# A change to a kernel

A Trainium2 kernel in raw Bass. Each change is traced through the code before it is run; then its result is given, and at the end why.

## The inputs

From the reference program:

~~~python
kernel_name = 'mk_prb_d4_jaxref_r8_c8f0d7'
~~~

The reference program's inputs, by name, type and shape:

~~~text
L0_attn_hidden_states: float32 [4, 1024, 256]
L0_attn_w_qkv: float32 [768, 256]
L0_attn_b_qkv: float32 [768]
L0_ffn_Wsh_up: float32 [2, 256, 128]
L0_ffn_Wsh_down: float32 [2, 128, 256]
L0_ffn_Wrt_up: float32 [16, 256, 128]
L0_ffn_Wrt_down: float32 [16, 128, 256]
L0_ffn_W_router: float32 [256, 16]
L1_attn_wq: float32 [256, 256]
L1_attn_wk: float32 [256, 256]
L1_attn_wv: float32 [256, 256]
L1_attn_wo: float32 [256, 256]
L1_attn_lq1: float32 [32]
L1_attn_lk1: float32 [32]
L1_attn_lq2: float32 [32]
L1_attn_lk2: float32 [32]
L1_ffn_gate_cp: float32 [2033]
L1_ffn_up_cp: float32 [2033]
L1_ffn_down_cp: float32 [2033]
L2_attn_norm1_w: float32 [256]
L2_attn_norm1_b: float32 [256]
L2_attn_norm2_w: float32 [256]
L2_attn_norm2_b: float32 [256]
L2_attn_time_decay: float32 [256]
L2_attn_time_faaaa: float32 [256]
L2_attn_Wr: float32 [256, 256]
L2_attn_Wk: float32 [256, 256]
L2_attn_Wv: float32 [256, 256]
L2_attn_Wo: float32 [256, 256]
L2_attn_time_mix_r: float32 [1, 1, 256]
L2_attn_time_mix_k: float32 [1, 1, 256]
L2_attn_time_mix_v: float32 [1, 1, 256]
L2_attn_Wcr: float32 [256, 256]
L2_attn_Wck: float32 [256, 768]
L2_attn_Wcv: float32 [768, 256]
L2_attn_cm_mix: float32 [1, 1, 256]
L2_ffn_w_gate_up: float32 [2048, 256]
L2_ffn_w_proj: float32 [256, 1024]
L3_attn_w_qkv: float32 [768, 256]
L3_attn_b_qkv: float32 [768]
L3_attn_w_out: float32 [256, 256]
L3_attn_b_out: float32 [256]
L3_ffn_gate_w: float32 [8, 256]
L3_ffn_w_up: float32 [704, 256]
L3_ffn_w_gate: float32 [704, 256]
L3_ffn_w_down: float32 [256, 704]
L3_ffn_up_A: float32 [8, 16, 256]
L3_ffn_up_B: float32 [8, 704, 16]
L3_ffn_gate_A: float32 [8, 16, 256]
L3_ffn_gate_B: float32 [8, 704, 16]
L3_ffn_down_A: float32 [8, 16, 704]
L3_ffn_down_B: float32 [8, 256, 16]
~~~

## The kernel

This version passes the check below. Parts that the changes do not touch are left out, as marked.

~~~python
import concourse.bass as bass
from concourse import mybir
from contextlib import ExitStack, contextmanager
import numpy as np
F32 = mybir.dt.float32
F16 = mybir.dt.float16
BF16 = mybir.dt.bfloat16
F32R = mybir.dt.float32r
U32 = mybir.dt.uint32
ALU = mybir.AluOpType
ACT = mybir.ActivationFunctionType
AX = mybir.AxisListType
RMAX = bass.bass_isa.ReduceOp.max
# ... lines 14 to 19 stand in the diff
NC = S // CH
TC = CH // P
HD = 16
NM = 16
LN_EPS = 1e-5
RMS_EPS = 1.1920929e-07
NEG = -1.0e30
# ... lines 27 to 29 left out
F2 = 768
H3, E3, R3 = 704, 8, 16
M3 = -(-H3 // P)
# ... lines 33 to 40 stand in the diff
@contextmanager
def stage(nc, *names, pool=False):
    with ExitStack() as ctx:
        sems = [ctx.enter_context(nc.semaphore(n)) for n in names]
# ... lines 45 to 51 left out
        self.engine, self.sem, self.count = engine, sem, 0
# ... lines 53 to 63 left out
def sum_place(m, batch, t):
    if batch is None:
        return m.acc[:, t, :]
    return m.x[:, bass.ds(batch * NT + t, 1), :].rearrange("p a c -> p (a c)")
class Arena:
    def __init__(self, tensor, start=0):
        self.tensor, self.at = tensor, start
    def take(self, *dims, dtype=F32):
        n = int(np.prod(dims))
        words = n if dtype in (F32, F32R, U32) else -(-n // 2)
        ap = self.tensor[:, self.at:self.at + words]
        self.at += words
        assert self.at <= self.tensor.shape[1], self.at
        return view(ap if dtype == ap.dtype else ap.bitcast(dtype), *dims)
def rows(dram, p=P):
    return dram.rearrange("(k p) n -> p k n", p=p)
def setup_constants(nc, m, io):
    with stage(nc, "cleared", "selected", "psum_cleared", "tables_in", pool=True) as (block, cleared, selected, psum_cleared, tables_in):
# ... lines 82 to 98 stand in the diff
        def _(dve):
            dve.memset(m.ps[:, :, :], 0.0).then_inc(psum_cleared, 1)
            dve.wait_ge(selected, 1)
            dve.tensor_copy(m.ident_h[:, :], m.ident[:, :])
            dve.tensor_copy(m.ident_b[:, :], m.ident[:, :])
# ... lines 104 to 112 left out
def load_weights(nc, pairs, later=(), later_in=None):
    with stage(nc, "weights_in") as (block, weights_in):
        @block.sync
        def _(sp):
# ... lines 117 to 120 left out
            sp.wait_ge(weights_in, 16 * len(pairs))
# ... lines 122 to 127 left out
class Normalisation:
    SEMAPHORES = ("src_in", "stats", "std_in", "std_done", "rstd_in", "normed", "tile_turned", "pair_stored")
# ... lines 130 to 132 left out
        self.after = after
# ... lines 134 to 170 left out
    def scalar(self, act):
# ... lines 172 to 178 left out
        for i in range(NT // 2):
            act.wait_ge(self.turned, 2 * (i + 1))
            cols = slice(2 * i * P, 2 * (i + 1) * P)
# ... lines 182 to 201 left out
def normalise_twice(nc, m, f, batch, scale_w, scale_b):
    n = len(Normalisation.SEMAPHORES)
    seconds = [f"second_{name}" for name in Normalisation.SEMAPHORES]
    with stage(nc, *Normalisation.SEMAPHORES, *seconds, pool=True) as (block, *sems):
        first = Normalisation(m, m.acc, f.xn, m.xn_t, sems[:n], xload=batch)
        second = Normalisation(m, f.xn, f.n, f.h_t[:, :, 1:S + 1], sems[n:], scale_w=scale_w, scale_b=scale_b,
# ... lines 208 to 223 left out
def attention_operands(nc, m, a, src, batch, out_bias, wqkv, bias, table, rms, heads, vd):
    gh = 2 * NM
    behind = 1 if rms else 0
    lag = 2 + behind
# ... lines 228 to 231 left out
    half = HD // 2
# ... lines 233 to 239 left out
    with stage(nc, *names, *Normalisation.SEMAPHORES, pool=True) as (block, proj, taken, steps, pool_done, rotated, hi, stacked, turned, stored,
# ... lines 241 to 275 left out
            def take(t):
                qk = a.qk[:, t % 3, :]
                v_out = a.v[:, t, :, 0:vd]
                dve.wait_ge(proj, t + 1)
                if t >= 3:
                    dve.wait_ge(stacked, 2 * (t - 2))
                psv = m.ps[:, 2 * (t % 2) + 1, 0:D].rearrange("p (h c) -> p h c", h=heads)
                if bias is not None:
                    dve.tensor_tensor(qk, m.ps[:, 2 * (t % 2), :], bias[:, 0:512], ALU.add).then_inc(taken, 1)
                    dve.tensor_tensor(v_out, psv, bias[:, 512:768].rearrange("p (h c) -> p h c", h=heads),
                                      ALU.add).then_inc(taken, 1)
                else:
                    dve.tensor_copy(qk, m.ps[:, 2 * (t % 2), :]).then_inc(taken, 1)
                    dve.tensor_copy(v_out, psv).then_inc(taken, 1)
# ... lines 290 to 320 left out
        def _(act):
# ... lines 322 to 335 left out
            def high(t):
                qk3 = a.qk[:, t % 3, :].rearrange("p (h c) -> p h c", c=HD)
                act.wait_ge(rotated, t + 1)
                if t == 0:
                    act.wait_ge(cleared, 3)
                act.activation(slots(a.qs, t % 2)[:, :, 0:2, :],
                               qk3[:, 0:NM, :].unsqueeze(2).broadcast_to([P, NM, 2, HD]), ACT.Copy).then_inc(hi, 1)
# ... lines 343 to 356 left out
        def _(pool):
            pool.memset(a.qs[:, :, :].bitcast(F32), 0.0).then_inc(cleared, 1)
            pool.memset(a.ks[:, :, :].bitcast(F32), 0.0).then_inc(cleared, 1)
            pool.wait_ge(cleared, 2)
            pool.memset(a.ks[:, :, :].rearrange("p b (h c) -> p b h c", c=64)[:, :, :, M_ROW:M_ROW + 2],
                        1.0).then_inc(cleared, 1)
            pool.memset(a.v[:, :, :, vd:vd + 1], 1.0)
            for t in range(NT):
# ... lines 365 to 367 left out
                pool.tensor_tensor(qs4[:, :, 2, :], qk3[:, 0:NM, :], qs4[:, :, 0, :], ALU.subtract).then_inc(stacked, 1)
                pool.tensor_tensor(ks4[:, :, 1, :], qk3[:, NM:2 * NM, :], ks4[:, :, 0, :],
                                   ALU.subtract).then_inc(stacked, 1)
class MaximumPass:
    SEMAPHORES = ("score_pair_in", "score_pair_out", "max_steps", "max_split", "max_rows_set_0", "max_rows_set_1")
    def __init__(self, m, a, sems):
        self.m, self.a, self.maps = m, a, 4
        self.pair_in, self.pair_out, self.steps, self.split_done, *self.rows_set = sems
        self.step_count = 0
        self.items, self.done = [], {}
        for g in range(NM // self.maps):
            i = 0
            for j in range(self.maps // 2):
                for qt in range(NT):
                    for c in range(qt // TC + 1):
                        self.items.append(("pair", g, j, qt, c))
                        i += 1
                        if i == 4 and g:
                            self.items.append(("turn", g - 1))
# ... lines 387 to 398 stand in the diff
    def pair_banks(self, n):
        return self.m.ps[:, self.banks[n]:self.banks[n] + 2, :]
    def tensor_item(self, pe, n):
        m, a = self.m, self.a
        out = self.pair_banks(n)
        if self.items[n][0] == "turn":
            g = self.items[n][1]
            pe.wait_ge(self.split_done, g + 1)
        before = [i for i in range(n) if self.banks[i] == self.banks[n]]
# ... lines 408 to 415 left out
        _, g, j, qt, c = self.items[n]
        w = min(CH, (qt + 1) * P - c * CH)
# ... lines 418 to 428 stand in the diff
    def step(self, dve, instruction):
        self.step_count += 1
        instruction.then_inc(self.steps, 1)
        dve.wait_ge(self.steps, self.step_count)
    def tensor_share(self, pe, key):
        for n in self.share.get(key, ()):
            self.tensor_item(pe, n)
    def vector_share(self, dve, key):
        for n in self.share.get(key, ()):
            self.vector_item(dve, n)
    def vector_start(self, dve):
        self.step(dve, dve.memset(self.a.mp[:, :, :, :], NEG))
    def vector_item(self, dve, n):
        a, out = self.a, self.pair_banks(n)
        dve.wait_ge(self.pair_in, n + 1)
        if self.items[n][0] == "turn":
            g = self.items[n][1]
            if g >= 2:
                dve.wait_ge(self.rows_set[g % 2], 16 * self.maps * (g // 2))
# ... lines 448 to 452 left out
        dve.reduce_max(a.mp[:, 2 * j:2 * j + 2, qt, c], out[:, :, 0:w], AX.X).then_inc(self.pair_out, 1)
# ... lines 454 to 459 left out
    def sync_rows(self, sp):
        for n, item in enumerate(self.items):
            if item[0] == "turn":
                g = item[1]
                sp.wait_ge(self.pair_out, n + 1)
                for h in range(self.maps):
                    r0 = M_ROW + 64 * (h % 2)
                    sp.dma_start(self.a.q[r0:r0 + 2, (g * self.maps + h) // 2, :],
                                 self.a.mrow[2 * h:2 * h + 2, g % 2, :]).then_inc(self.rows_set[g % 2], 16)
        for rows_set in self.rows_set:
            sp.wait_ge(rows_set, 16 * NM // 2)
def attention(nc, m, a, maps, width):
# ... lines 472 to 478 stand in the diff
        if v // pairs % NT < TC:
            slots += [(v, 0), (v, 1)]
        else:
            slots += [(v, None)]
    first_slot.append(len(slots))
    def place(v):
        n, j = divmod(v, pairs)
        g, kt = divmod(n, NT)
# ... lines 487 to 489 left out
    with stage(nc, "scored", "exped", "masked", "summed", "evac") as (block, scored, exped, masked, summed, evac):
        @block.tensor
        def _(pe):
            def score(v):
                g, kt, pair = place(v)
                s = first_slot[v]
                end = first_slot[v + 1]
                if end > 3:
                    pe.wait_ge(exped, end - 3)
                for c in range(kt // TC, NC):
                    q0 = max(kt * P, c * CH)
                    for odd in range(2):
                        half = slice(64 * odd, 64 * odd + 64)
                        b = bank(s + odd) + c if kt < TC else bank(s) + odd
                        last = pe.matmul(m.ps[:, b, q0 - c * CH:CH], a.k[half, pair, kt * P:(kt + 1) * P],
# ... lines 505 to 514 stand in the diff
                    for hh in range(maps):
                        h = g * maps + hh
                        p = a.p[:, (maps * n + hh) % ring, q0:(c + 1) * CH]
                        vh = h * a.v.shape[2] // NM
# ... lines 519 to 532 stand in the diff
                act.wait_ge(summed, NT * g + TC * (c + 1))
                act.activation(a.o[:, g, c * CH:(c + 1) * CH], m.ps[:, c, :], ACT.Copy).then_inc(evac, 1)
            for s, (v, odd) in enumerate(slots):
                g, kt, pair = place(v)
                act.wait_ge(scored, s + 1)
                if v >= ring // 2:
                    act.wait_ge(summed, (v - ring // 2) // pairs + 1)
# ... lines 540 to 554 left out
        def _(dve):
            keep = m.tri[:, :].unsqueeze(1).broadcast_to([P, 2, P])
            for v in range(n_pair):
                g, kt, pair = place(v)
                dve.wait_ge(exped, first_slot[v + 1])
                diag = a.p[:, 2 * v % ring:2 * v % ring + 2, kt * P:(kt + 1) * P]
                dve.tensor_tensor(diag, diag, keep, ALU.min).then_inc(masked, 1)
def attention_finish(nc, m, a, maps, width, wout, out_scale, batch=None, stored=None):
    groups = NM // maps
    banks = groups * P // CH
    with stage(nc, "turned", "steps", "given", "y_turned", "y_stored", "projected", "added") as \
            (block, turned, steps, given, y_turned, y_stored, projected, added):
        if stored is not None:
# ... lines 568 to 570 left out
            def _(sp):
                for t in range(0, NT, TC):
                    sp.wait_ge(added, t + TC)
                    tiles = bass.ds(batch * NT + t, TC)
                    sp.dma_start(by_batch[:, tiles, :], m.x[:, tiles, :]).then_inc(out_stored, 16)
        @block.tensor
        def _(pe):
# ... lines 578 to 584 left out
            def project(t):
                pe.wait_ge(y_stored, t + 1)
                if t >= 1:
                    pe.wait_ge(added, t)
# ... lines 589 to 617 left out
            def add(t):
                dve.wait_ge(projected, t + 1)
                dve.scalar_tensor_tensor(sum_place(m, batch, t), m.ps[:, 7, 0:D], out_scale, sum_so_far(m, batch, t),
                                         ALU.mult, ALU.add).then_inc(added, 1)
# ... lines 622 to 663 left out
def attention_memory(m, ar, heads, vd, groups, ring):
    a = Memory()
    a.o = Arena(ar.tensor, ar.at).take(groups, S)
    ar.take(S)
    key_place = ar.at
    a.qk_t = ar.take(NM // 2, 2, S, dtype=F16)
    a.q, a.k = a.qk_t[:, :, 0, :], a.qk_t[:, :, 1, :]
    a.v = ar.take(NT, heads, vd + 1)
    a.mp = ar.take(4, NT, 2)
    a.mf = ar.take(4, NT)
    a.mt = ar.take(2, NT, 8, dtype=F16)
    a.mrow = ar.take(2, S, dtype=F16)
    base = ar.at
    a.free = base
    a.p = ar.take(ring, S)
    pre = Arena(ar.tensor, base)
    a.qk = pre.take(3, 512)
    a.t1 = pre.take(2, 512)
    a.t2 = pre.take(2, 512)
    a.qs = pre.take(2, NM * 64, dtype=F16)
    a.ks = pre.take(2, NM * 64, dtype=F16)
    post = Arena(ar.tensor, base)
    a.y = post.take(2, D)
    a.yt = post.take(2, D)
    a.z = post.take(D)
    pre = Arena(ar.tensor, key_place)
    a.xn = pre.take(NT, D)
    a.x_in = pre.take(NT, D)
    return a
# ... lines 693 to 696 left out
    ar = Arena(data)
    f.inter = ar.take(3, CH)
    f.gate = ar.take(2, CH)
    ar = Arena(parts)
# ... lines 701 to 703 left out
def gated_ffn(nc, m, f, wg, wu, wd, rms, batch):
    ni = F1 // P
    units = NC * ni
    with stage(nc, "x_high", "x_low", "upped", "silued", "gated", "high", "low", "square_even", "square_odd", "summed",
# ... lines 708 to 737 left out
            def down(c):
                pe.wait_ge(low, ni * (c + 1))
                if rms and c < NC - 1:
                    sum_squares(c)
                for j in range(TC):
                    if rms and c == NC - 1 and j == 2:
                        pe.wait_ge(gated, units)
                        sum_squares(c)
                    t = c * TC + j
                    if j % 2 == 0:
                        if c >= 1:
                            pe.wait_ge(added, t - TC + 2)
                        if rms and j == 2 and c < NC - 1:
                            pe.wait_ge(ms_in, c + 1)
                    terms = [(i, q) for i in range(ni) for q in products]
                    for i, (wp, hp) in terms:
                        last = pe.matmul(m.ps[:, 6 + j // 2, (j % 2) * D:(j % 2 + 1) * D],
                                         f.h[:, hp, c % 2, i, j * P:(j + 1) * P], wd[wp][:, i, :],
                                         start=(i, (wp, hp)) == terms[0], stop=(i, (wp, hp)) == terms[-1])
                    if j % 2 == 1:
                        last.then_inc(downed, 1)
# ... lines 759 to 792 left out
        def _(dve):
            step = Steps(dve, steps)
            def split_x(c):
                for k in range(KD):
                    dve.wait_ge(x_high, KD * c + k + 1)
                    cols = slice(c * CH, (c + 1) * CH)
# ... lines 799 to 805 left out
            def mean_squares(c):
                cols = slice(c * TC, (c + 1) * TC)
# ... lines 808 to 811 left out
            def add(c):
                for j in range(TC):
                    t = c * TC + j
                    dve.wait_ge(downed, t // 2 + 1)
                    out = m.ps[:, 6 + j // 2, (j % 2) * D:(j % 2 + 1) * D]
                    if rms:
                        dve.scalar_tensor_tensor(sum_place(m, batch, t), out, inv[:, t:t + 1], m.acc[:, t, :],
                                                 ALU.mult, ALU.add).then_inc(added, 1)
                    else:
                        dve.tensor_tensor(sum_place(m, batch, t), out, m.acc[:, t, :], ALU.add).then_inc(added, 1)
# ... lines 822 to 849 left out
        if rms:
            @block.gpsimd
            def _(pool):
                for n in range(units):
# ... lines 854 to 864 left out
                    if i >= 1:
                        if i >= 2:
                            pool.wait_ge(summed, adds(n - 1))
                        pool.tensor_tensor(f.acc[:, c, :], f.acc[:, c, :], f.sq[:, n % 2, :], ALU.add).then_inc(summed, 1)
class Routing:
    SEMAPHORES = ("logits", "route_steps", "shifted", "exped")
# ... lines 871 to 894 left out
        step = self.step
# ... lines 896 to 918 left out
def experts(nc, m, f, a, w_router, wup, wdown, weights):
    ne = E_SH + E_RT
    units = NC * ne
    n_max = len(MaximumPass.SEMAPHORES)
    with stage(nc, "upped", "gelued", "downed", "added", *MaximumPass.SEMAPHORES, *Routing.SEMAPHORES) as \
# ... lines 924 to 935 stand in the diff
        def _(pe):
            def down(n, j):
                c, e = divmod(n, ne)
                if j == 0:
                    pe.wait_ge(gelued, n + 1)
                u = n * TC + j
                if j % 2 == 0 and n >= 1:
                    pe.wait_ge(added, u - TC + 2)
                last = pe.matmul(product(n, j), f.mid[:, n % 3, j * P:(j + 1) * P], wdown[:, e, :],
                                 start=True, stop=True)
                if j % 2 == 1:
                    last.then_inc(downed, 1)
            routing.tensor(pe)
            pe.wait_ge(*weights)
            for n in range(units + 1):
                if n < units:
                    c, e = divmod(n, ne)
                    if n == 1:
                        pe.wait_ge(routing.shifted, 1)
                    if n >= 2:
                        pe.wait_ge(gelued, n - 1)
# ... lines 957 to 967 stand in the diff
        def _(act):
            for n in range(units):
                act.wait_ge(upped, n + 1)
                if n >= 3:
                    act.wait_ge(downed, TC // 2 * (n - 2))
# ... lines 973 to 976 left out
        def _(dve):
            def add(n, j):
                c, e = divmod(n, ne)
                u = n * TC + j
                t = c * TC + j
                dve.wait_ge(downed, u // 2 + 1)
                if e >= 1:
                    dve.wait_ge(added, u - TC + 1)
                out = product(n, j)
                if e < E_SH:
                    dve.tensor_tensor(m.acc[:, t, :], out, m.acc[:, t, :], ALU.add).then_inc(added, 1)
                else:
                    dve.scalar_tensor_tensor(m.acc[:, t, :], out, f.gate_w[:, t, e - E_SH:e - E_SH + 1],
                                             m.acc[:, t, :], ALU.mult, ALU.add).then_inc(added, 1)
            mp.vector_start(dve)
            routing.vector(dve, 0)
# ... lines 993 to 1002 stand in the diff
        def _(sp):
            mp.sync_rows(sp)
def spline_weights(nc, m, f, io, wg, wu, wd):
    nt = F1 // P
    with stage(nc, "windows_in", "basis_in_0", "basis_in_1", "formed", "steps", "turned", "stored", "split",
# ... lines 1008 to 1012 left out
        tiles = [("gu", t) for t in range(nt)] + [("d", t) for t in range(nt)]
        units = []
# ... lines 1015 to 1218 left out
def channel_mix(nc, m, f, w):
    nf = F2 // P
    with stage(nc, "mixed", "steps", "upped", "squared", "gate_in", "gated", "downed", "scaled", "added") as \
            (block, mixed, steps, upped, squared, gate_in, gated, downed, scaled, added):
        @block.tensor
        def _(pe):
            def down(c):
                for j in range(TC):
                    t = c * TC + j
                    if t >= 2:
                        pe.wait_ge(gated, t - 1)
                    for k in range(KD):
                        last = pe.matmul(m.ps[:, 4 + t % 2, 0:D], f.mix[:, 0, k, t * P:(t + 1) * P], w.wcr[:, k, :],
                                         start=(k == 0), stop=(k == KD - 1))
                    last.then_inc(gate_in, 1)
                    pe.wait_ge(squared, nf * (c + 1))
                    if t >= 2:
                        pe.wait_ge(scaled, t - 1)
                    for i in range(nf):
                        last = pe.matmul(m.ps[:, 6 + t % 2, 0:D], f.kc[:, c, i, j * P:(j + 1) * P], w.wcv[:, i, :],
                                         start=(i == 0), stop=(i == nf - 1))
                    last.then_inc(downed, 1)
# ... lines 1241 to 1341 left out
                    dve.tensor_copy(f.wx[:, r, t, :], f.tw[:, t, r:r + 1].broadcast_to([P, P])).then_inc(spread, 1)
def lora_experts(nc, m, f, w, a, batch, weights):
    with stage(nc, "low_in", "low_read", "low_made", "firsts", "seconds", "silued", "gated", "weighted", "mixed",
# ... lines 1345 to 1448 stand in the diff
        @block.vector
        def _(dve):
# ... lines 1451 to 1528 stand in the diff
            mp.sync_rows(sp)
def program(nc, io, out):
    with ExitStack() as ctx:
        def sb(name, shape, dt=F32):
            return ctx.enter_context(nc.sbuf_tensor(name, shape, dt))
        m = Memory()
        m.ps = ctx.enter_context(nc.psum_tensor("ps", [P, 8, CH], F32))
        m.x = sb("x_all", [P, B * NT, D])
# ... lines 1537 to 1544 stand in the diff
        m.cos = sb("cos", [P, 2, NT, HD])
        m.sin = sb("sin", [P, 2, NT, HD])
        m.small = sb("small", [P, 8 * NM])
        m.norm = sb("norm", [P, 2, 11 * NT])
        m.lam = sb("lam", [P, 1])
# ... lines 1550 to 1562 left out
        with place("arena0", ARENA) as arena:
# ... lines 1564 to 1572 left out
                    (wdown, io.w_down0.rearrange("e p n -> p e n")),
                    *[(m.x[:, i * NT:(i + 1) * NT, :], rows(io.x[i])) for i in range(1, B)]]
# ... lines 1575 to 1581 stand in the diff
            f.gate_w = ar.take(NT, E_RT)
            f.top = ar.take(NT, 8)
# ... lines 1584 to 1591 left out
        fixed, split = 2 * NT * D + 3 * KD * D + KD * D + 4 * NM * HD, 6 * KD * F1
# ... lines 1593 to 1624 left out
        fixed, split = 12000, 3 * KD * F1
# ... lines 1626 to 1685 left out
        with place("arena3", ARENA) as arena:
# ... lines 1687 to 1703 left out
            late = [(w.up, rows(io.up3)), (w.gate, rows(io.gate3)), (w.down, rows(io.down3)),
                    (w.a[:, :, 0:P], rows(io.up_a)), (w.a[:, :, P:2 * P], rows(io.gate_a)),
                    (w.b[:, 0, :], io.up_b), (w.b[:, 1, :], io.gate_b), (w.da, rows(io.down_a)),
                    (w.db, io.down_b)]
# ... lines 1708 to 1714 stand in the diff
            f.lg = ar.take(NT, E3)
            f.top = ar.take(NT, 8)
# ... lines 1717 to 1721 left out
            f.oh = ar.take(2, S)
            f.wb = ar.take(2, S)
            at = ar.at
# ... lines 1725 to 1736 stand in the diff
                lora_experts(nc, m, f, w, a, b, (late_in, late_done))
                attention(nc, m, a, 4, 32)
                attention_finish(nc, m, a, 4, 32, wo, 1.0, b, (out, out_stored))
        with nc.Block() as block:
            @block.sync
            def _(sp):
                sp.wait_ge(out_stored, 16 * B * NC)
# ... lines 1744 to 1786 left out
    for n, key in (("mix_r", "time_mix_r"), ("mix_k", "time_mix_k"), ("mix_v", "time_mix_v"), ("mix_c", "cm_mix"),
                   ("td", "time_decay"), ("tf", "time_faaaa"), ("n1w", "norm1_w"), ("n1b", "norm1_b"),
                   ("n2w", "norm2_w"), ("n2b", "norm2_b")):
# ... lines 1790 to 1825 left out
~~~

## The check

Each version is built for the chip and then run in the instruction-level simulator with its race detector on. The run must end, and the outputs must be finite and agree with the reference within bounds. A version can fail by a data race, a semaphore race, a deadlock, NaN or inf, wrong values, a read of memory that it has not written, or a refusal by the build. The simulator fills memory that was never written with NaN and refuses most reads of bytes that still belong to an earlier tile.

## Change 1, to the kernel above

~~~diff
--- before.py
+++ after.py
@@ -14,6 +14,7 @@
 RADD = bass.bass_isa.ReduceOp.add
 B, S, D = 4, 1024, 256
 P = 128
+H = P // 2
 NT = S // P
 KD = D // P
 CH = 512
@@ -33,8 +34,10 @@
 LAMBDA_INIT = 0.2
 NSEG = 6
 GROUP = 64
-ARENA = 43560
-MIXED = M3 + 3
+ARENA = 43520
+QT = 256
+NQ = S // QT
+MIXED = M3 + 4
 M_ROW = 48
 class Memory:
     pass
@@ -82,17 +85,33 @@
         @block.gpsimd
         def _(pool):
             pool.memset(m.ident[:, :], 0.0).then_inc(cleared, 1)
-            pool.memset(m.mask_qk[:, :], 0.0).then_inc(cleared, 1)
+            pool.memset(m.mask_row[:, :, :], 0.0).then_inc(cleared, 1)
+            pool.memset(m.mask_col[:, :, :], 0.0).then_inc(cleared, 1)
             pool.memset(m.tri[:, :], KEEP).then_inc(cleared, 1)
             pool.memset(m.ones_col[:, :], 1.0)
             pool.iota(m.iota16[:, :], [[1, 16]], base=0, channel_multiplier=0, allow_small_or_imprecise_dtypes=True)
             pool.iota(m.iota_x[:, :], [[1, E3], [0, R3]], base=0, channel_multiplier=0,
                       allow_small_or_imprecise_dtypes=True)
-            pool.wait_ge(cleared, 3)
+            pool.wait_ge(cleared, 4)
             pool.affine_select(out=m.ident[:, :], in_=m.ident[:, :], compare_op=ALU.not_equal, fill=1.0,
                                base=0, pattern=[[-1, P]], channel_multiplier=1).then_inc(selected, 1)
-            pool.affine_select(out=m.mask_qk[:, :], in_=m.mask_qk[:, :], compare_op=ALU.is_ge, fill=NEG,
-                               base=0, pattern=[[-1, P]], channel_multiplier=1).then_inc(selected, 1)
+            n = 1
+            for h in range(2):
+                half = slice(H * h, H * h + H)
+                for j in range(2):
+                    last = slice(H * h, H * h + H - j)
+                    pool.affine_select(out=m.mask_row[last, j, :], in_=m.mask_row[last, j, :], compare_op=ALU.not_equal,
+                                       fill=1.0, base=H * j, pattern=[[-1, P]], channel_multiplier=1).then_inc(selected, 1)
+                    pool.affine_select(out=m.mask_col[half, j, :], in_=m.mask_col[half, j, :], compare_op=ALU.is_ge,
+                                       fill=NEG, base=0, pattern=[[-1, H]], channel_multiplier=1).then_inc(selected, 1)
+                    n += 2
+                pool.wait_ge(selected, n)
+                pool.affine_select(out=m.mask_row[half, 1, :], in_=m.mask_row[half, 1, :], compare_op=ALU.is_ge,
+                                   fill=1.0, base=P * (H - 1) - H, pattern=[[1, P]], channel_multiplier=-P).then_inc(selected, 1)
+                pool.affine_select(out=m.mask_col[half, 1, :], in_=m.mask_col[half, 1, :], compare_op=ALU.is_ge,
+                                   fill=NEG, base=H - 2, pattern=[[0, H]], channel_multiplier=-1).then_inc(selected, 1)
+                n += 2
+            pool.wait_ge(selected, n)
             pool.affine_select(out=m.tri[:, :], in_=m.tri[:, :], compare_op=ALU.is_ge, fill=0.0,
                                base=0, pattern=[[1, P]], channel_multiplier=-1).then_inc(selected, 1)
         @block.vector
@@ -387,12 +406,12 @@
             self.done[len(self.items) - 1] = g
         self.items.append(("turn", NM // self.maps - 1))
         self.banks, self.share = [], {}
-    def share_out(self, slots):
+    def share_out(self, slots, group):
         total = 0.0
         for key, number, banks in slots:
             total += number
             start = len(self.banks)
-            while len(self.banks) < min(round(total), len(self.items)):
+            while len(self.banks) < min(group * round(total / group), len(self.items)):
                 self.banks.append(banks[len(self.banks) % len(banks)])
             self.share[key] = range(start, len(self.banks))
         assert len(self.banks) == len(self.items)
@@ -418,11 +437,13 @@
         diag = qt // TC == c
         pair = g * self.maps // 2 + j
         if diag:
-            for odd in range(2):
-                pe.matmul(out[:, odd, w - P:w], m.ident_b[:, :], m.mask_qk[:, :], start=True, stop=False,
-                          skip_group_check=True)
+            for i in range(2):
+                for odd in range(2):
+                    half = slice(H * odd, H * odd + H)
+                    pe.matmul(out[:, odd, w - P + H * i:w - P + H * i + H], m.mask_row[half, i, :],
+                              m.mask_col[half, i, :], start=(i == 0), stop=False, skip_group_check=True)
         for odd in range(2):
-            half = slice(64 * odd, 64 * odd + 64)
+            half = slice(H * odd, H * odd + H)
             last = pe.matmul(out[:, odd, 0:w], a.q[half, pair, qt * P:(qt + 1) * P],
                              a.k[half, pair, c * CH:c * CH + w], start=not diag, stop=True, skip_group_check=True)
         last.then_inc(self.pair_in, 1)
@@ -472,7 +493,7 @@
     groups, pairs = NM // maps, maps // 2
     n_pair = pairs * groups * NT
     ring = a.p.shape[1]
-    lag = 1 if maps == 4 else 2
+    lag = 2
     first_slot, slots = [], []
     for v in range(n_pair):
         first_slot.append(len(slots))
@@ -505,10 +526,11 @@
                                          a.q[half, pair, q0:(c + 1) * CH], start=True, stop=True)
                         if c == NC - 1 and (kt < TC or odd == 1):
                             last.then_inc(scored, 1)
-            def values(n):
+            def values(n, chunks):
                 g, kt = divmod(n, NT)
-                pe.wait_ge(masked, pairs * (n + 1))
-                for c in range(kt // TC, NC):
+                if chunks:
+                    pe.wait_ge(masked, pairs * (n + 1))
+                for c in chunks:
                     if kt == 0 and g >= 1:
                         pe.wait_ge(evac, NC * (g - 1) + c + 1)
                     q0 = max(kt * P, c * CH)
@@ -519,14 +541,14 @@
                         w = a.v.shape[3]
                         last = pe.matmul(m.ps[width * hh:width * hh + w, c, q0 - c * CH:CH], a.v[:, kt, vh, :], p,
                                          start=(kt == 0), stop=(kt == TC * (c + 1) - 1))
-                last.then_inc(summed, 1)
-            for n in range(groups * NT):
+                    if c == NC - 1:
+                        last.then_inc(summed, 1)
+            for n in range(groups * NT + lag):
+                chunks = range((n - lag) % NT // TC, NC) if n >= lag else range(0)
                 for j in range(pairs):
-                    score(pairs * n + j)
-                if n >= lag:
-                    values(n - lag)
-            for n in range(groups * NT - lag, groups * NT):
-                values(n)
+                    if n < groups * NT:
+                        score(pairs * n + j)
+                    values(n - lag, chunks if pairs == 1 else chunks[:1] if j == 0 else chunks[1:])
         @block.scalar
         def _(act):
             def store(g, c):
@@ -924,12 +946,9 @@
             (block, upped, gelued, downed, added, *sems):
         mp = MaximumPass(m, a, sems[:n_max])
         routing = Routing(m, f, w_router, sems[n_max:])
-        slots = KD + TC
         lightly = Routing.PARTS
         per_step = len(mp.items) / (units - lightly)
-        up = 0.9 * per_step / KD
-        mp.share_out([((n, i), up if i < KD else (per_step - KD * up) / TC, (4, 6))
-                      for n in range(lightly, units) for i in range(slots)])
+        mp.share_out([((n, i), per_step / 2, (4, 6)) for n in range(lightly, units) for i in range(2)], 2)
         def product(n, j):
             return m.ps[:, 2 + j // 2, (j % 2) * D:(j % 2 + 1) * D]
         @block.tensor
@@ -957,11 +976,11 @@
                     for k in range(KD):
                         last = pe.matmul(m.ps[:, n % 2, :], wup[:, e, k, :], m.xn_t[:, k, c * CH:(c + 1) * CH],
                                          start=(k == 0), stop=(k == KD - 1))
-                        if k == KD - 1:
-                            last.then_inc(upped, 1)
-                        mp.tensor_share(pe, (n, k))
+                    last.then_inc(upped, 1)
+                    mp.tensor_share(pe, (n, 0))
                 for j in range(TC):
-                    mp.tensor_share(pe, (n, KD + j))
+                    if j == TC // 2:
+                        mp.tensor_share(pe, (n, 1))
                     if n >= 1:
                         down(n - 1, j)
         @block.scalar
@@ -993,10 +1012,10 @@
             for n in range(units + 1):
                 if 1 <= n < Routing.PARTS:
                     routing.vector(dve, n)
-                for k in range(KD):
-                    mp.vector_share(dve, (n, k))
+                mp.vector_share(dve, (n, 0))
                 for j in range(TC):
-                    mp.vector_share(dve, (n, KD + j))
+                    if j == TC // 2:
+                        mp.vector_share(dve, (n, 1))
                     if n >= 1:
                         add(n - 1, j)
         @block.sync
@@ -1345,104 +1364,103 @@
                "lowered", "masked", "u_made", "downed", "added", *MaximumPass.SEMAPHORES, pool=True) as \
             (block, low_in, low_read, low_made, firsts, seconds, silued, gated, weighted, mixed,
              lowered, masked, u_made, downed, added, *max_sems):
-        units = NC * M3
+        units = NQ * M3
+        tiles = QT // P
         slots = []
         for n in range(units):
-            up = [("first", n, i) for i in range(2 * (KD + 1))]
-            slots += up + [("second", n, j) for j in range(2) if n >= 1]
-            if n == M3 + 2:
-                slots += [("down", 0, j, i) for j in range(TC) for i in range(3)]
+            slots += [("first", n), ("second", n)]
+            if n >= M3 + 2 and n % M3 == 2:
+                slots += [("down", n // M3 - 1)]
         mp = MaximumPass(m, a, max_sems)
-        fixed = {"down": 0.5, "second": 0.5}
-        left = len(mp.items) - sum(fixed.get(key[0], 0) for key in slots)
-        rate = left / sum(key[0] == "first" for key in slots)
-        mp.share_out([(key, fixed.get(key[0], rate), (6,)) for key in slots])
-        def down_bank(c, j):
-            return (4, 0)[c] + j // 2
+        mp.share_out([(key, len(mp.items) / len(slots), (4, 6)) for key in slots], 2)
+        def columns(q):
+            return slice(q * QT, (q + 1) * QT)
+        def part(n, j):
+            return m.ps[:, n % 2, j * QT:(j + 1) * QT]
         @block.tensor
         def _(pe):
             def low(c):
                 for j in range(2):
                     for k in range(KD):
-                        last = pe.matmul(m.ps[:, 4 - 2 * c + j, :], w.a[:, k, j * P:(j + 1) * P],
+                        last = pe.matmul(m.ps[:, 2 * c + j, :], w.a[:, k, j * P:(j + 1) * P],
                                          m.xn_t[:, k, c * CH:(c + 1) * CH], start=(k == 0), stop=(k == KD - 1))
                     last.then_inc(low_in, 1)
             def first(n):
-                c, i = divmod(n, M3)
+                q, i = divmod(n, M3)
                 if n >= 2:
                     pe.wait_ge(gated, 2 * (n - 1))
-                if n == 1:
-                    pe.wait_ge(low_read, 4)
-                if i == 0:
-                    pe.wait_ge(low_made, 2 * (c + 1))
+                else:
+                    pe.wait_ge(low_read, n + 1)
+                if n % (CH // QT * M3) == 0:
+                    pe.wait_ge(low_made, 2 * (q * QT // CH + 1))
                 for j, wt in enumerate((w.up, w.gate)):
                     for k in range(KD):
-                        pe.matmul(m.ps[:, 2 * (n % 2) + j, :], wt[:, k, i * P:(i + 1) * P],
-                                  m.xn_t[:, k, c * CH:(c + 1) * CH], start=(k == 0), stop=False)
-                        mp.tensor_share(pe, ("first", n, 3 * j + k))
-                    pe.matmul(m.ps[:, 2 * (n % 2) + j, :], w.b[:, j, i * P:(i + 1) * P],
-                              f.m0[:, c, j, :], start=False, stop=True).then_inc(firsts, 1)
-                    mp.tensor_share(pe, ("first", n, 3 * j + KD))
+                        pe.matmul(part(n, j), wt[:, k, i * P:(i + 1) * P], m.xn_t[:, k, columns(q)],
+                                  start=(j == 0 and k == 0), stop=False, skip_group_check=True)
+                    last = pe.matmul(part(n, j), w.b[:, j, i * P:(i + 1) * P], f.m0[:, j, columns(q)],
+                                     start=False, stop=True, skip_group_check=True)
+                    if j == 0:
+                        mp.tensor_share(pe, ("first", n))
+                last.then_inc(firsts, 1)
             def second(n):
-                c, i = divmod(n, M3)
+                q, i = divmod(n, M3)
                 pe.wait_ge(gated, 2 * n + 1)
                 for j in range(2):
-                    pe.matmul(m.ps[:, 2 * (n % 2) + j, :], w.b[:, j, i * P:(i + 1) * P], f.md[:, c, j, :],
-                              start=False, stop=True, skip_group_check=True).then_inc(seconds, 1)
-                    mp.tensor_share(pe, ("second", n + 1, j))
+                    last = pe.matmul(part(n, j), w.b[:, j, i * P:(i + 1) * P], f.md[:, j, columns(q)],
+                                     start=False, stop=True, skip_group_check=True)
+                last.then_inc(seconds, 1)
             def lower(n):
-                c, i = divmod(n, M3)
+                q, i = divmod(n, M3)
                 pe.wait_ge(weighted, 2 * (n + 1))
                 if n == 0:
-                    pe.wait_ge(low_read, 2)
-                if i == 0 and c >= 1:
-                    pe.wait_ge(added, TC * c)
+                    pe.wait_ge(low_read, 3)
+                if i == 0 and q >= 1:
+                    pe.wait_ge(masked, 2 * q)
                 for r in range(2):
-                    last = pe.matmul(m.ps[:, 4 + r, :], w.da[:, i, :], f.h[:, r, n % 2, :],
-                                     start=(i == 0), stop=(i == M3 - 1))
+                    last = pe.matmul(m.ps[:, 2, r * QT:(r + 1) * QT], w.da[:, i, :], f.h[:, r, n % 3, :],
+                                     start=(i == 0 and r == 0), stop=(i == M3 - 1), skip_group_check=True)
                 last.then_inc(lowered, 1)
-            def down(c):
-                pe.wait_ge(mixed, M3 * (c + 1))
-                if c == 0:
-                    pe.wait_ge(u_made, 1)
+            def down(q):
+                pe.wait_ge(mixed, M3 * (q + 1))
+                if q >= 1:
+                    pe.wait_ge(added, tiles * q)
                 else:
-                    pe.wait_ge(gated, 2 * (units - 1))
-                for j in range(TC):
-                    out = m.ps[:, down_bank(c, j), (j % 2) * D:(j % 2 + 1) * D]
+                    pe.wait_ge(low_read, 4)
+                for j in range(tiles):
+                    out = m.ps[:, 3, j * D:(j + 1) * D]
                     for i in range(M3):
-                        pe.matmul(out, f.mixed[:, (c * M3 + i) % MIXED, j * P:(j + 1) * P], w.down[:, i, :],
-                                  start=(i == 0), stop=False)
-                        if i % 2 == 1:
-                            mp.tensor_share(pe, ("down", c, j, i // 2))
-                    if j == 0 and c >= 1:
-                        pe.wait_ge(u_made, c + 1)
-                    last = pe.matmul(out, f.u[:, j * P:(j + 1) * P], w.db[:, :], start=False, stop=True)
-                    if j % 2 == 1:
-                        last.then_inc(downed, 1)
+                        pe.matmul(out, f.mixed[:, (q * M3 + i) % MIXED, j * P:(j + 1) * P], w.down[:, i, :],
+                                  start=(i == 0 and j == 0), stop=False, skip_group_check=True)
+                    if j == 0:
+                        pe.wait_ge(u_made, q + 1)
+                    last = pe.matmul(out, f.u[:, q % 2, j * P:(j + 1) * P], w.db[:, :], start=False, stop=True,
+                                     skip_group_check=True)
+                    if j == 0:
+                        mp.tensor_share(pe, ("down", q))
+                last.then_inc(downed, 1)
             pe.wait_ge(*weights)
             low(0)
             low(1)
             for n in range(units):
                 first(n)
-                if n == M3 + 3:
-                    lower(M3)
                 if n >= 1:
                     second(n - 1)
-                if n >= 2 and n != M3 + 2:
+                mp.tensor_share(pe, ("second", n))
+                if n >= 2:
                     lower(n - 2)
-                if n == M3 + 2:
-                    down(0)
+                if n >= M3 + 2 and n % M3 == 2:
+                    down(n // M3 - 1)
             second(units - 1)
             lower(units - 2)
             lower(units - 1)
-            down(1)
+            down(NQ - 1)
         @block.scalar
         def _(act):
             def silu(n, r):
-                act.wait_ge((firsts, seconds)[r], 2 * n + 1)
+                act.wait_ge((firsts, seconds)[r], n + 1)
                 if n >= 1:
                     act.wait_ge(gated, 2 * (n - 1) + r + 1)
-                act.activation(f.s[:, r, :], m.ps[:, 2 * (n % 2), :], ACT.Silu).then_inc(silued, 1)
+                act.activation(f.s[:, r, :], part(n, 0), ACT.Silu).then_inc(silued, 1)
             for n in range(units):
                 silu(n, 0)
                 silu(n, 1)
@@ -1451,78 +1469,66 @@
             def low(c):
                 cols = slice(c * CH, (c + 1) * CH)
                 for j in range(2):
-                    low_out = m.ps[:, 4 - 2 * c + j, :]
+                    low_out = m.ps[:, 2 * c + j, :]
                     dve.wait_ge(low_in, 2 * c + j + 1)
-                    mp.step(dve, dve.tensor_tensor(f.m0[:, c, j, :], f.oh[:, 0, cols], low_out, ALU.mult))
-                    dve.tensor_tensor(f.md[:, c, j, :], f.oh[:, 1, cols], low_out, ALU.mult).then_inc(low_read, 1)
+                    mp.step(dve, dve.tensor_tensor(f.m0[:, j, cols], f.oh[:, 0, cols], low_out, ALU.mult))
+                    dve.tensor_tensor(f.md[:, j, cols], f.oh[:, 1, cols], low_out, ALU.mult).then_inc(low_read, 1)
                     dve.wait_ge(low_read, 2 * c + j + 1)
-                    dve.tensor_tensor(f.md[:, c, j, :], f.md[:, c, j, :], f.m0[:, c, j, :],
+                    dve.tensor_tensor(f.md[:, j, cols], f.md[:, j, cols], f.m0[:, j, cols],
                                       ALU.subtract).then_inc(low_made, 1)
             def gate(n, r):
                 dve.wait_ge(silued, 2 * n + r + 1)
-                dve.wait_ge((firsts, seconds)[r], 2 * n + 2)
-                if n >= 2:
-                    dve.wait_ge(lowered, n - 1)
-                    dve.wait_ge(mixed, n - 1)
-                dve.tensor_tensor(f.h[:, r, n % 2, :], f.s[:, r, :], m.ps[:, 2 * (n % 2) + 1, :],
-                                  ALU.mult).then_inc(gated, 1)
-            def lowrank(c):
-                cols = slice(c * CH, (c + 1) * CH)
-                dve.wait_ge(lowered, M3 * (c + 1))
-                if c >= 1:
-                    dve.wait_ge(downed, TC // 2 * c)
-                dve.tensor_tensor(f.u[:, :], f.oh[:, 0, cols], m.ps[:, 4, :], ALU.mult).then_inc(masked, 1)
-                dve.tensor_tensor(f.uu[:, :], f.oh[:, 1, cols], m.ps[:, 5, :], ALU.mult).then_inc(masked, 1)
-                dve.wait_ge(masked, 2 * (c + 1))
-                dve.tensor_tensor(f.u[:, :], f.u[:, :], f.uu[:, :], ALU.add).then_inc(u_made, 1)
-            def add(c):
-                for j in range(TC):
-                    t = c * TC + j
-                    for i in range(3):
-                        mp.vector_share(dve, ("down", c, j, i))
-                    if j % 2 == 1:
-                        dve.wait_ge(downed, t // 2 + 1)
-                        for u in (t - 1, t):
-                            dve.tensor_tensor(sum_place(m, batch, u), sum_place(m, batch, u),
-                                              m.ps[:, down_bank(c, u % TC), (u % 2) * D:(u % 2 + 1) * D],
-                                              ALU.add).then_inc(added, 1)
-            def up_share(n):
-                for i in range(2 * (KD + 1)):
-                    mp.vector_share(dve, ("first", n, i))
-            def second_share(n):
-                for j in range(2):
-                    mp.vector_share(dve, ("second", n, j))
+                if n >= 3:
+                    dve.wait_ge(lowered, n - 2)
+                    dve.wait_ge(mixed, n - 2)
+                dve.tensor_tensor(f.h[:, r, n % 3, :], f.s[:, r, :], part(n, 1), ALU.mult).then_inc(gated, 1)
+            def lowrank(q):
+                dve.wait_ge(lowered, M3 * (q + 1))
+                if q >= 2:
+                    dve.wait_ge(downed, q - 1)
+                u = f.u[:, q % 2, :]
+                dve.tensor_tensor(u, f.oh[:, 0, columns(q)], m.ps[:, 2, 0:QT], ALU.mult).then_inc(masked, 1)
+                if q >= 1:
+                    dve.wait_ge(u_made, q)
+                dve.tensor_tensor(f.uu[:, :], f.oh[:, 1, columns(q)], m.ps[:, 2, QT:2 * QT],
+                                  ALU.mult).then_inc(masked, 1)
+                dve.wait_ge(masked, 2 * (q + 1))
+                dve.tensor_tensor(u, u, f.uu[:, :], ALU.add).then_inc(u_made, 1)
+            def add(q):
+                mp.vector_share(dve, ("down", q))
+                dve.wait_ge(downed, q + 1)
+                for j in range(tiles):
+                    t = q * tiles + j
+                    dve.tensor_tensor(sum_place(m, batch, t), sum_place(m, batch, t), m.ps[:, 3, j * D:(j + 1) * D],
+                                      ALU.add).then_inc(added, 1)
             mp.vector_start(dve)
             low(0)
             low(1)
             for n in range(units):
-                up_share(n)
-                if n == M3 + 3:
-                    gate(n - 1, 0)
-                second_share(n)
+                mp.vector_share(dve, ("first", n))
                 if n >= 1:
                     gate(n - 1, 1)
-                if n == M3 + 2:
-                    add(0)
-                else:
-                    gate(n, 0)
-                if n == M3 + 1:
-                    lowrank(0)
+                mp.vector_share(dve, ("second", n))
+                gate(n, 0)
+                if n >= M3 + 1 and n % M3 == 1:
+                    lowrank(n // M3 - 1)
+                if n >= M3 + 2 and n % M3 == 2:
+                    add(n // M3 - 1)
             gate(units - 1, 1)
-            lowrank(1)
-            add(1)
+            lowrank(NQ - 1)
+            add(NQ - 1)
         @block.gpsimd
         def _(pool):
             for n in range(units):
-                c, i = divmod(n, M3)
+                q = n // M3
                 for r in range(2):
                     pool.wait_ge(gated, 2 * n + r + 1)
-                    pool.tensor_tensor(f.h[:, r, n % 2, :], f.h[:, r, n % 2, :], f.wb[:, r, c * CH:(c + 1) * CH],
+                    pool.tensor_tensor(f.h[:, r, n % 3, :], f.h[:, r, n % 3, :], f.wb[:, r, columns(q)],
                                        ALU.mult).then_inc(weighted, 1)
                 pool.wait_ge(weighted, 2 * (n + 1))
                 if n >= MIXED:
-                    pool.wait_ge(downed, TC // 2)
-                pool.tensor_tensor(f.mixed[:, n % MIXED, :], f.h[:, 0, n % 2, :], f.h[:, 1, n % 2, :],
+                    pool.wait_ge(downed, (n - MIXED) // M3 + 1)
+                pool.tensor_tensor(f.mixed[:, n % MIXED, :], f.h[:, 0, n % 3, :], f.h[:, 1, n % 3, :],
                                    ALU.add).then_inc(mixed, 1)
         @block.sync
         def _(sp):
@@ -1537,8 +1543,9 @@
         m.ident = sb("ident", [P, P])
         m.ident_h = sb("ident_h", [P, P], F16)
         m.ident_b = sb("ident_b", [P, P], BF16)
-        m.mask_qk = sb("mask_qk", [P, P], BF16)
-        m.tri = sb("tri", [P, P])
+        m.mask_row = sb("mask_row", [P, 2, P], BF16)
+        m.mask_col = sb("mask_col", [P, 2, H], BF16)
+        m.tri = sb("tri", [P, P], BF16)
         m.ones_col = sb("ones_col", [P, 1])
         m.iota16 = sb("iota16", [P, E_RT])
         m.iota_x = sb("iota_x", [P, P])
@@ -1575,7 +1582,7 @@
             load_weights(nc, early, late, late_in)
             late_done += 16 * len(late)
             base = ar.at
-            a = attention_memory(m, ar, NM, HD, NM // 4, 8)
+            a = attention_memory(m, ar, NM, HD, NM // 4, 10)
             f = Memory()
             ar = Arena(arena, a.free)
             f.prob = ar.take(NT, E_RT)
@@ -1708,7 +1715,7 @@
             load_weights(nc, early, late, late_in)
             late_done += 16 * len(late)
             base = ar.at
-            a = attention_memory(m, ar, NM, HD, NM // 4, 8)
+            a = attention_memory(m, ar, NM, HD, NM // 4, 10)
             m.acc = None
             f = Memory()
             ar = Arena(arena, a.free)
@@ -1725,12 +1732,13 @@
             f.ohx = ar.take(2, NT, P)
             f.wx = ar.take(2, NT, P)
             ar = Arena(arena, at)
-            f.m0 = ar.take(NC, 2, CH)
-            f.md = ar.take(NC, 2, CH)
-            f.s = ar.take(2, CH)
-            f.h = ar.take(2, 2, CH)
-            f.mixed = ar.take(MIXED, CH)
-            f.uu, f.u = a.o[:, 0, 0:CH], a.o[:, 0, CH:S]
+            f.m0 = ar.take(2, S)
+            f.md = ar.take(2, S)
+            f.s = ar.take(2, QT)
+            f.h = ar.take(2, 3, QT)
+            f.mixed = ar.take(MIXED, QT)
+            f.uu = ar.take(QT)
+            f.u = ar.take(2, QT)
             with nc.Fori(0, B) as b:
                 attention_operands(nc, m, a, a.x_in, b, bo, wqkv, bqkv, 1, False, NM, HD)
                 route_pairs(nc, m, f, w.route)
~~~

### Trace

1. The diff in order.
- Constants: `H = 64`, `ARENA` 43560 to 43520 words, `QT = 256`, `NQ = 4`, `MIXED = M3 + 4`.
- `setup_constants`: `mask_qk` becomes `mask_row`/`mask_col`; `cleared` waits for 4, `selected` counts grow.
- `share_out`: whole groups of items.
- `tensor_item`: diagonal mask is four K=64 matmuls.
- `attention`: `lag = 2`; `values` split by chunk; ring 8 to 10 at two calls.
- `experts`: two shares a step.
- `lora_experts`: 256-column quarters, banks 0/1 (up and gate), 2 (lowered), 3 (down), 4 to 7 (maximum pass), `f.h` three deep, `f.u` two deep.
- Declarations: `tri` is BF16, buffers resized.

2. Mask contents. For j=0, `base=H*j` with +p−q puts 1 at q=p, and `mask_col[p,0,k]` is NEG for k>p. Rows q<64 mask keys k>q, and rows q≥64 get 0. For j=1, rows 0..62 have 1 at q=64+p, with NEG for k>p. Row 63: the row select gives 8000+q−128·63 = q−64, so q<64 gets 1; the column select gives 62−63<0, so all NEG. Thus q<64 masks all the upper 64 keys, and q=127 masks none. Does row 63 disturb other rows? For p≤62 the value is at least 64, so they are kept. The mask is exactly causal.

3. Setup order. Four memsets raise `cleared`, then `wait_ge(cleared, 4)`. `ident` gives selected=1. Half 0 adds four, waits for 5, adds two; half 1 adds four, waits for 11, adds two; the last wait is 13. Each second-pass select reads bytes covered by its wait, and different halves do not overlap. Slices start at partitions 0 or 64. PE uses of the masks lie in later stages.

4. Mask matmuls in PSUM. With i=0, `start=True` clears each odd's own bank; i=1 writes the other 64 columns, whose bits are clear, so it overwrites. The q·k product has `start=not diag`, False: it adds on the last 128 columns and overwrites elsewhere. Could two row tiles meet in one bank? The mask uses `half = slice(H * odd, ...)` for bank `odd`, the same rows as q·k there. The Trainium skill (PSUM page) forbids different row tiles in one bank at once; each of these banks sees one.

5. `share_out`. Items: per group 2·(4·1+4·2)=24 pairs, so 96, plus four turns: 100, even. Totals reach 100, so the rounding ends at 2·50 and the assert holds. In lora there are 48+3=51 slots, 0.98 of a pair each, so at most two items a slot, on banks 4 and 6. Is the final turn (item 99) stuck behind item 98 in one slot? It waits for `split_done` from DVE's item 98, which needs only `pair_in` 99, already issued; DVE reaches that slot with nothing owed by later PE work. It closes.

6. `experts`. PE order per n is up, share 0, down 0 and 1, share 1, down 2 and 3; DVE order is share 0, add 0 and 1, share 1, add 2 and 3. `downed` for the first pair is raised at j=1, before share 1. Both engines take the same item order.

7. `attention`, maps 4, ring 10. Exp(v) waits `summed >= (v-5)//2+1`. PE at score(2n) needs, at most, the first slot of v=2n−1: summed (2n−6)//2+1 = n−2, given by values(n−3) in the prior trip. score(2n+1) needs v=2n: (2n−5)//2+1 = n−2, the same. With ring 8 this second figure would be n−1, a cycle, since values(n−2) is then only half issued; the ring change at both visible `attention_memory` calls removes it.

8. Counts in `values`. For kt<4 the chunks are 0 and 1: chunk 0 after the first score, chunk 1 after the second, and `summed` rises only at c=1. For kt≥4 `chunks[:1]` is chunk 1 and `chunks[1:]` is empty, with no wait and no increment. One increment per n either way. n runs to 33, so the last two values run with no score. P slots: (4n+hh)%10 equals 2v%10 plus parity, and pairs never wrap. The placement of `store` on ACT is among the left-out lines. Its printed waits, `NT*g+TC*(c+1)`, still name completed accumulations: chunk 0's last write is kt=3, and PE's next group waits on `evac`. Whether the store call sits early enough for the split loop is not visible.

9. Lora startup. Low outputs use banks 0 to 3. first(0) waits low_read 1, first(1) 2, lower(0) 3, down(0) 4: each is the bank it overwrites. `low_made` is 2 for n=0 and 4 for n=12 (q=2), where columns 512 on begin.

10. Banks 0/1. The start at j=0,k=0 clears the bank; the gate half has start False and overwrites, then accumulates. second(n) waits gated 2n+1, after both ACT's silu and DVE's gate. silu(n,1) waits seconds n+1. For what it reads, gate(n,r) now waits only `silued`; is the gate half ordered? `firsts` and `seconds` are raised by the final j=1 matmul, silu waits for that, so the order is transitive, and ACT and DVE never read the bank together. first(n+2) waits gated 2(n+1).

11. `f.h` slot n%3: gate(n) waits lowered n−2 and mixed n−2, both readers of n−3. At n=8 it needs 6: lower(5) ran in PE trip 7. No cycle.

12. Bank 2. lowrank(0) at DVE n=7 waits lowered 6, from PE trip 7; lower(6) in trip 8 waits masked 2. Only i=0,r=0 starts; r=1 overwrites cleared columns. `f.u[q%2]` waits downed q−1, the reader two back; `f.uu` waits u_made q.

13. Bank 3. down(0) at n=8 waits mixed 6 and u_made 1; down(1) at n=14 waits added 2, given at DVE n=8; down(3) waits mixed 24, added 6, u_made 4. Pool n=10 waits downed 1 and n=22 waits downed 3, from PE trips 8 and 20; the slot n−10 belongs to down((n−10)//6). The end: second(23), gate(23,1), lower(23), lowrank(3), down(3), add(3). All met.

14. PE and DVE interlock. The item in first(n) waits DVE's previous slot, second(n−1), preceded by gate(n−2,1), whose second(n−2) was issued in trip n−1. down's item waits DVE's second-slot share in the same trip, preceded by gate(n−1,1). No loop.

15. Space. Visible lora buffers from `at`: 2048+2048+512+1536+2560+256+512=9472 words against 11776, 2304 fewer, while the ARENA fell by 40. Attention to the end of `a.p` takes 12576+10240=22816 words from its start; lora's f region (4096+9472 and small tiles above a.free) still reaches further. Arena0's weights are left out. Fixed tiles: +256 words of BF16 in mask_row (512 B), +256 B mask_col, −256 B mask_qk, −256 B tri, −160 B ARENA: +96 B. The total cannot be formed.

16. `tri` in BF16: min of the diagonal block with KEEP or 0. Zero is exact, and KEEP has to be large; its value is left out. Both DVE inputs start at partition 0.

17. No fault is established. The riskiest new access is the ring reuse with split values, closed by `if v >= ring // 2` against ring 10; next, gate's read in the shared bank, closed by `silued` behind `last.then_inc(firsts, 1)`. Residual risk is the unseen store placement and the space totals. The forecast is a pass.

Verdict before the run: it passes the check (chance of passing: 78 in 100).

### Result

The version passed the check.

## Why change 1 passed

A near version failed with a data race:

~~~text
RaceCondition: Serialization hazard (Pool instruction with Q7 core 0 reading SBUF partitions 64-79 then Pool instruction with Q7 core 4 reading SBUF partitions 64-79): the earlier instruction is Pool instruction #25 and engine Pool is only synchronized with Pool instructions through #23 when the current instruction issues; two Q7 cores both reading, or both writing, the same 16 SBUF partitions at the same time can corrupt data and hang the Pool engine (seen on trn2 hardware). Make the Pool engine wait for the earlier instruction's completion before it issues the current one.
Earlier instruction:
[cut]
~~~

From that version to this one:

~~~diff
--- before.py
+++ after.py
@@ -112,4 +112,5 @@
                                    fill=NEG, base=H - 2, pattern=[[0, H]], channel_multiplier=-1).then_inc(selected, 1)
                 n += 2
+            pool.wait_ge(selected, n)
             pool.affine_select(out=m.tri[:, :], in_=m.tri[:, :], compare_op=ALU.is_ge, fill=0.0,
                                base=0, pattern=[[1, P]], channel_multiplier=-1).then_inc(selected, 1)
~~~

The easiest place to break is the Pool sequence in `setup_constants`. The new selects on `half = slice(H * h, H * h + H)` start at partition 64 for `h = 1`, so Q7 core 0 serves partitions 64-79. The `tri` select starts at partition 0, so core 4 serves 64-79.

Different tensors do not help: the message forbids two cores reading, or both writing, the same 16 partitions at once. That rule comes from the message. The Trainium skill's GPSIMD page adds that consecutive Pool instructions are no barrier between cores.

`selected` runs 1, 5, 7, 11, 13. The wait for 11 leaves the last two half-1 selects open, and the final `pool.wait_ge(selected, n)`, with n = 13, closes them before `tri`. The near version lacks only that line. Its message says core 0 then core 4, #25 outstanding, synchronised through #23, which fits exactly two open selects. #25 is likely the last `mask_col` select.

The opposite change of start, from `ident` to half 1, is covered by the wait for 5. Half 0's two open selects touch only partitions 0-63. Before the change, the printed `ident`, `mask_qk` and `tri` selects all started at partition 0, so each core kept its own partitions and no such wait was needed.

On a chip. No chip run of this version is shown, and a pass in the simulator leaves that open.

The trace in hindsight. The forecast was right. Step 3 counted the waits correctly, up to 13, but closed on bytes and tensors; it never asked which Q7 core serves partitions 64-79, so the line that mattered was counted and its purpose missed. Step 17 likewise put the riskiest access elsewhere.

Step 14 is false where it says "waits DVE's previous slot, second(n−1)": for n = 9, 15 and 21 the previous slot is `("down", n // M3 - 1)`. DVE reaches it after `gate(n - 1, 0)`, whose `firsts` came in the prior trip, so no loop forms.

Steps 8, 15 and 16 rested partly on left-out lines. The pass settles the store placement, the fit in space and KEEP's size for this check only.

To carry over. When a change gives Pool instructions a new start partition, recount which Q7 core serves each 16-partition block and require a completion wait or an explicit drain before a Pool instruction with another start in which a different core reads a block that the earlier one also reads, or writes a block that it also writes, even when the tensors differ.
